# A change to a kernel

A Trainium2 kernel in raw Bass. Each change is traced through the code before it is run; then its result is given, and at the end why.

## The inputs

The reference program's inputs, by name, type and shape:

~~~text
L0_attn_x: float32 [2, 512, 256]
L0_attn_w_qkv: float32 [768, 256]
L0_attn_b_qkv: float32 [768]
L0_attn_w_out: float32 [256, 256]
L0_attn_b_out: float32 [256]
L0_ffn_router_w: float32 [8, 256]
L0_ffn_w1: float32 [8, 256, 128]
L0_ffn_w2: float32 [8, 256, 128]
L0_ffn_w3: float32 [8, 128, 256]
L1_attn_W_qkv: float32 [8192, 256]
L1_attn_W_z: float32 [4096, 256]
L1_attn_W_b: float32 [32, 256]
L1_attn_W_a: float32 [32, 256]
L1_attn_conv_w: float32 [8192, 1, 4]
L1_attn_dt_bias: float32 [32]
L1_attn_A_log: float32 [32]
L1_attn_norm_w: float32 [128]
L1_attn_W_out: float32 [256, 4096]
L1_ffn_Wsh_up: float32 [2, 256, 128]
L1_ffn_Wsh_down: float32 [2, 128, 256]
L1_ffn_Wrt_up: float32 [16, 256, 128]
L1_ffn_Wrt_down: float32 [16, 128, 256]
L1_ffn_W_router: float32 [256, 16]
~~~

## The kernel

This version passes the check below. Parts that the changes do not touch are left out, as marked.

~~~python
from contextlib import ExitStack
from itertools import islice
import numpy as np
import concourse.bass as bass
from concourse import mybir
F32 = mybir.dt.float32
BF16 = mybir.dt.bfloat16
F16 = mybir.dt.float16
F32R = mybir.dt.float32r
U32 = mybir.dt.uint32
ALU = mybir.AluOpType
ACT = mybir.ActivationFunctionType
AX = mybir.AxisListType
D = 256
NT = 8
# ... lines 16 to 26 stand in the diff
    c[:, C_ID:C_ID + 128] = np.eye(128)
    sel = c[:, C_SEL:C_SEL + 128]
# ... lines 29 to 32 left out
    def below(wd):
        bi, bj = i[:, None] // wd, i[None, :] // wd
        return np.eye(128) - 1.0 * ((bi == bj + 1) & (bj % 2 == 0))
    c[:, C_X1:C_X1 + 128] = below(1)
    c[:, C_Y1:C_Y1 + 128] = below(1).T
# ... lines 38 to 44 stand in the diff
PV_AT = {x: n + 1 for n, x in enumerate(x for x in STEPS if x[2] != 3)}
RANK = {
# ... lines 47 to 68 left out
class Part:
    def __init__(self, label, eng, cost, after, rank, takes):
        self.label, self.eng, self.cost, self.after, self.rank, self.takes = label, eng, cost, after, rank, takes
# ... lines 72 to 78 stand in the diff
        before = []
        for n, (eng, cost, *after) in enumerate(parts):
            after = set(before + [a for a in after if a])
            p = self.parts[label, eng] = Part(label, eng, cost, after,
                                              rank + RANK.get(label[0], {}).get(eng, 0.0), int(takes) if n == 0 else 0)
            before = [(label, eng)]
        p.gives = gives
    def arrange(self):
# ... lines 87 to 99 left out
        while ready:
            first = None
# ... lines 102 to 130 left out
def plan_experts0(P):
# ... lines 132 to 134 left out
    for k in range(16):
        e, b = divmod(k, 2)
        rank = -100 + 2 * k
        old = [(("exd", *divmod(k - 3, 2), q), "PE") for q in range(2)] if k > 2 else []
        x, y = ("exg", e, b), ("exv", e, b)
        P.add(x, rank, ("PE", 1.72), ("ACT", 0.62, *old), takes=True, gives=x)
        P.add(y, rank + 1, ("PE", 1.72), ("DVE", 0.69, (x, "ACT")), takes=True, gives=y)
        for q in range(2):
            z = "exd", e, b, q
            P.add(z, rank + 2, ("PE", 0.86, (y, "DVE")), ("DVE", 0.96, (("exd", e - 1, b, q), "DVE") if e else (("tp", 2), "DVE")),
                  takes=True, gives=z)
    for b in range(2):
        P.add(("g0", b), -60, ("ACT", 1.7, *[(("exd", 7, b, q), "DVE") for q in range(2)], (("g0", 0), "ACT") if b else None))
def plan_softmax0(P):
    P.add(("stack", 0), -300, ("SP", 20.0))
    P.add(("stack", 1), -300, ("SP", 26.0, (("stack", 0), "SP")))
# ... lines 151 to 160 left out
    for n, x in enumerate(STEPS):
        b, g, j = x
        part, no, rank = (4 - j) / 4, 4 * b + g, -190 + 80 * b + n % 16
        back = STEPS[n - 3] if n > 2 else None
        for k in range(2):
            before = ("sc", *x, 0) if k else ("sc", *STEPS[n - 1], 1) if n else None
            P.add(("sc", *x, k), rank, ("PE", 0.22 * part + 0.2, (("max", b), "SP"), before and (before, "PE")),
                  ("ACT", 0.2 + 0.83 * part, back and (("pv", *back), "PE"), before and (before, "ACT")), takes=2,
                  gives=("sc", *x, k))
# ... lines 170 to 177 left out
def plan_rows0(P):
# ... lines 179 to 187 left out
    for n in range(NT):
        b = n // 4
        old = [(("ln1", n - 1), e) for e in ("PE", "ACT", "DVE")] if n else [None] * 3
# ... lines 191 to 195 left out
    end = ("op", NT - 1), "DVE"
    for h in range(2):
# ... lines 198 to 206 stand in the diff
    for b in range(2):
        P.add(("gt", b), -9, ("PE", 1.48, *ready(b), (("spg",), "POOL")), ("ACT", 0.6), takes=True, gives=("gt", b))
# ... lines 209 to 215 left out
    P.add(("crow",), -9, ("PE", 0.44, (("pre", 3), "DVE")), ("ACT", 0.5), ("SP", 2.5), takes=True)
    P.parts[("crow",), "ACT"].gives = ("crow",)
# ... lines 218 to 224 stand in the diff
    for k, (what, b) in enumerate((("ck", 0), ("ck", 1), ("cq", 0), ("cq", 1))):
        to = old if what == "cq" else (("kn", h - 1, b), "PE") if h else None
# ... lines 227 to 233 left out
    for b in range(2):
        P.add(("KT", h, b), rank[8 + b], ("PE", 0.44, (("kns", h, b), "ACT")), ("ACT", 0.6, old), takes=True,
              gives=("KT", h, b))
def plan_values(P, h):
    rank = [4 * h - 2 + k / 3 for k in range(12)]
# ... lines 239 to 259 left out
def plan_inverse(P, u):
    h, rank = u // 4, u - 2
# ... lines 262 to 273 left out
    P.add(("x1", u), rank + 0.4, ("PE", 0.22, (("pl", u), "POOL"), (("cc", 1), "POOL")), ("DVE", 0.68, earlier(3, "r", "PE")), takes=True,
          gives=("x1", u))
    last = ("x1", u), "DVE"
    for k in LEVELS:
        rank += 0.35
        P.add(("a", u, k), rank + 0.4, ("PE", 0.12, last), ("DVE", 0.41, earlier(1, "b", "PE", k), (("cc", 2), "POOL")), takes=True,
              gives=("a", u, k))
        P.add(("b", u, k), rank + 0.4, ("PE", 0.24, (("a", u, k), "DVE"), (("py", u), "POOL")), ("ACT", 0.6), takes=True,
              gives=("b", u, k))
        last = ("b", u, k), "ACT"
    P.add(("r", u), rank + 0.5, ("PE", 0.45, last), ("DVE", 0.68, earlier(1, "w", "PE")), takes=True, gives=("r", u))
    P.add(("c", u), rank + 0.6, ("PE", 0.22, (("r", u), "DVE")), ("DVE", 0.68, earlier(1, "w", "PE")), takes=True,
          gives=("c", u))
    P.add(("w", u), rank + 0.7, ("PE", 0.22, (("c", u), "DVE")),
          ("DVE", 0.68, earlier(2, "so", "PE", 0), earlier(2, "so", "PE", 1)), takes=True, gives=("w", u))
def plan_state(P, u):
    (h, i), rank = divmod(u, 4), u + 0.5
    for b in range(2):
        old = (("so", u - 1, b), "DVE") if u else None
        if i:
            right = ("KS", u, b), "DVE"
            P.add(("KS", u, b), rank, ("PE", 0.87, old),
                  ("DVE", 0.69, (("Vt", h, b, i // 2), "ACT"), (("U", u - 1, b), "PE")), ("ACT", 0.75), takes=True,
                  gives=("KS", u, b))
        else:
            right = ("Vt", h, b, 0), "ACT"
# ... lines 300 to 306 stand in the diff
          ("POOL", 1.2, (("on", u - 2), "DVE") if u > 1 else None))
    gates = [(("Zt", h, (4 * b + i) // 2 * 2), "DVE") for b in range(2)]
    P.add(("on", u), rank + 0.4, ("DVE", 1.38, (("sq", u), "POOL"), *gates))
    P.add(("ot", u), rank + 0.5, ("PE", 0.44, (("on", u), "DVE")), ("ACT", 0.6, (("y", u - 1), "PE") if u else None),
          takes=True, gives=("ot", u))
    P.add(("y", u), rank + 0.6, ("PE", 1.72, (("ot", u), "ACT"), (("fWO", h), "POOL")), ("DVE", 0.69, (("cc", 3), "POOL") if u < 4 else None),
# ... lines 313 to 330 stand in the diff
    plan_experts0(P)
# ... lines 332 to 337 left out
            plan_fetches(P, h)
# ... lines 339 to 346 stand in the diff
for _eng in ORDER1:
# ... lines 348 to 383 left out
class Lane:
    def __init__(self, eng):
        self.eng, self.past = eng, {}
    def wait_ge(self, sem, value):
        if self.past.get(sem.name, 0) < value:
            self.past[sem.name] = value
            self.eng.wait_ge(sem, value)
def cols(u):
    h, i = u // 4, u % 4
    return [(32 * (4 * b + i) + 2 * h + v) for b in range(2) for v in range(2)]
def build(nc, A, out):
    with ExitStack() as ctx:
        def sem(name):
            return ctx.enter_context(nc.semaphore(name))
        def sb(name, shape, dt=F32, scope=None):
            return (scope or ctx).enter_context(nc.sbuf_tensor(name, shape, dt))
        ps = ctx.enter_context(nc.psum_tensor("ps", [128, 8, 512], F32))
        s_full = [sem("s_full%d" % b) for b in range(8)]
        s_free = [sem("s_free%d" % b) for b in range(8)]
        def full(*key):
            b, n = BANKS.place[key]
            return s_full[b], n
        def done(*key):
            b, n = BANKS.place[key]
            return s_free[b], n
        def bank(*key):
            return BANKS.place[key][0]
# ... lines 411 to 417 left out
        cst = sb("cst", [128, C_END])
        xt = sb("xt", [128, NT, D])
        xnT, XH = twins("xnT", "XH", [128, 2, 1024])
        x0 = ExitStack()
# ... lines 422 to 424 left out
        st = sb("st", [128, NT, D])
        facc = sb("facc", [128, NT, D])
        small = sb("small", [128, 640])
        s8 = sb("s8", [128, 3, NT, 16])
        mx8 = sb("mx8", [128, NT, 8])
# ... lines 430 to 436 stand in the diff
        cw = sb("cw", [128, HK, 4, 4])
        cb = sb("cb", [128, 2, 128], BF16)
# ... lines 439 to 448 left out
        KS = sb("KS", [128, 8, 1024], F32R, scope=sc)
# ... lines 450 to 455 left out
        hT0 = sb("hT", [128, 3, 512], scope=sc)
# ... lines 457 to 466 left out
        rB = sb("rB", [128, 2, 512], scope=sc)
        sc.close()
# ... lines 469 to 474 stand in the diff
        WV, WVl = twins("WV", "WVl", [128, 2, 2, 512])
# ... lines 476 to 480 left out
        KT = sb("KT", [128, 3, NT, 128])
# ... lines 482 to 502 left out
        O = sb("O", [128, 2, 4, 128])
# ... lines 504 to 514 stand in the diff
        mh = small[:, 536:544]
        so, ro = (small[:, a:a + 8].rearrange("p (s l) -> p s l", s=2) for a in (544, 552))
# ... lines 517 to 537 left out
        stats, mv, rs, eps = small[:, 0:48], small[:, 48:64], small[:, 64:72], small[:, 80:81]
        lnmv = mv.rearrange("p (n t) -> p n t", t=2)
# ... lines 540 to 545 stand in the diff
        s_lg, s_ld = sem("s_lg"), sem("s_ld")
        d_max = [sem("d_max%d" % b) for b in range(2)]
# ... lines 548 to 554 stand in the diff
        s_hWK, s_hWV, s_hup = sem("s_hWK"), sem("s_hWV"), sem("s_hup")
        s_sWK, s_sWV, s_sup = sem("s_sWK"), sem("s_sWV"), sem("s_sup")
        s_rel, s_lag, s_E = sem("s_rel"), sem("s_lag"), sem("s_E")
        s_ln = [sem("s_ln%d" % n) for n in range(2)]
        s_root = [sem("s_root%d" % n) for n in range(2)]
# ... lines 560 to 566 stand in the diff
        s_dd, s_da, s_const, s_y0 = sem("s_dd"), sem("s_da"), sem("s_const"), sem("s_yacc0")
        s_raw, s_tap, s_sqk, s_rk, s_rn, s_th, s_wo = (sem(n) for n in (
            "s_raw", "s_tap", "s_sqk", "s_rk", "s_rn", "s_th", "s_wo"))
        s_m, s_mh, s_lt, s_y1, s_ml = (sem(n) for n in ("s_m", "s_mh", "s_lt", "s_y1", "s_ml"))
        s_rh, s_d2, s_sqo, s_r0, s_ro, s_on = (sem(n) for n in ("s_rh", "s_d2", "s_sqo", "s_r0", "s_ro", "s_on"))
        s_fs, s_fm, s_fx = sem("s_fs"), sem("s_fm"), sem("s_fx")
# ... lines 573 to 576 left out
        def conv_tile(x):
            kind, h = x[:2]
# ... lines 579 to 586 left out
        def run_sync(sp):
# ... lines 588 to 623 left out
            def fetch_up(e):
                sp.dma_start(up[:, e % 2], chunked(A["up"][e])).then_inc(d_up[e % 2], 16)
                sp.dma_start(dn_w[:, e % 2], A["down"][e]).then_inc(d_up[e % 2], 16)
            fetch(WK, "WK", 0, d_WK)
            fetch(WK, "WK", 1, d_WK)
            for x in ORDER1["SP"]:
                what, h = x[0], x[-1]
                if what == "max":
                    b = x[1]
                    w.wait_ge(*done("tn", b))
                    sp.dma_start(rowmax[b], MT[:, 512 * b:512 * b + 512].bitcast(F32)).then_inc(d_max[b], 16)
                    src = rowmax[b].rearrange("(g r k) n -> r k g n", r=2, k=2)
                    w.wait_ge(d_max[b], 16)
                    for r in range(2):
                        sp.dma_start(QS[64 * r + 48:64 * r + 50, :, 512 * b:512 * b + 512].bitcast(F32),
                                     src[r]).then_inc(d_maxq[b], 16)
                elif what in ("fWV", "fWO", "fup") and h < 2:
# ... lines 641 to 643 left out
                    elif what == "fWO":
                        fetch(WO, "WO", h, d_WO)
# ... lines 646 to 651 stand in the diff
                    w.wait_ge(d_crow, 16)
                elif what == "row":
                    if h >= RCS:
                        w.wait_ge(s_E, nth("ACT", "dec", h - RCS))
                    p0 = 32 * (h % 4) + 2 * (h // 4)
                    src = crow.rearrange("(b c) t -> b c t", b=2)[:, p0:p0 + 2, :]
                    for b in range(2):
                        sp.dma_start(RC[:, h % RCS, 2 * b:2 * b + 2, :],
                                     src[b].unsqueeze(0).broadcast_to((128, 2, 128))).then_inc(d_row[h % RCS], 16)
# ... lines 661 to 670 left out
                        w.wait_ge(*full("Zt", h - 2, n))
                    fetch(WV, "WV", h, d_WV)
# ... lines 673 to 687 stand in the diff
            def enter(*key):
                for s, n in room(*key):
                    w.wait_ge(s, n)
                return bank(*key)
# ... lines 692 to 697 left out
            def signal(m, *key):
                m.then_inc(full(*key)[0], 1)
# ... lines 700 to 732 left out
            for x in ORDER1["PE"]:
# ... lines 734 to 905 left out
                elif what == "dn":
                    e, b, q = x[1:]
                    bk = enter(*x)
                    w.wait_ge(*done("up", e, b))
# ... lines 910 to 915 stand in the diff
                    h, i = u // 4, u % 4
                    bk = enter(*x)
# ... lines 918 to 1039 left out
        def run_vector(dve):
            w = Lane(dve)
            def leave(m, *key):
                m.then_inc(done(*key)[0], 1)
# ... lines 1044 to 1069 left out
            def gates(layer, E_, c):
                st_ = s_top[layer]
                t, g = s8[:, 1, :, 0:E_], gate[:, :, 0:E_]
                io = iota[:, 0:E_].unsqueeze(1).broadcast_to((128, NT, E_))
                w.wait_ge(st_, c)
                w.wait_ge(d_cst, 16)
                dve.tensor_tensor(g, io, wide(top_i[:, :, 0], E_), ALU.is_equal).then_inc(st_, 1)
                w.wait_ge(st_, c + 1)
                dve.tensor_tensor(g, g, wide(top_w[:, :, 0], E_), ALU.mult).then_inc(st_, 1)
                dve.tensor_tensor(t, io, wide(top_i[:, :, 1], E_), ALU.is_equal).then_inc(st_, 1)
                w.wait_ge(st_, c + 3)
                dve.tensor_tensor(t, t, wide(top_w[:, :, 1], E_), ALU.mult).then_inc(st_, 1)
                w.wait_ge(st_, c + 4)
                dve.tensor_tensor(g, g, t, ALU.add).then_inc(st_, 1)
            def softmax_of_two():
                st_ = s_top[0]
                w.wait_ge(s_topx[0], 1)
                dve.tensor_scalar(top_r, top_d, 1.0, None, ALU.add).then_inc(st_, 1)
                w.wait_ge(st_, 5)
                dve.reciprocal(top_w[:, :, 0], top_r).then_inc(st_, 1)
                w.wait_ge(st_, 6)
                dve.tensor_tensor(top_w[:, :, 1], top_d, top_w[:, :, 0], ALU.mult).then_inc(st_, 1)
            def top2_of_all(lg, E_):
                st_ = s_top[1]
                w.wait_ge(s_topx[1], 1)
                dve.tensor_reduce(top_s, lg, AX.X, ALU.add).then_inc(st_, 1)
                w.wait_ge(st_, 3)
                dve.reciprocal(top_s, top_s).then_inc(st_, 1)
                w.wait_ge(st_, 4)
                dve.tensor_tensor(lg, lg, wide(top_s, E_), ALU.mult).then_inc(st_, 1)
# ... lines 1100 to 1106 stand in the diff
                m = dve.bn_stats(stats[:, 6 * n:6 * n + 6], xt[:, n, :])
            m.then_inc(s_ln[0], 1)
# ... lines 1109 to 1133 left out
            for x in ORDER1["DVE"]:
# ... lines 1135 to 1297 left out
                elif what == "dn":
                    e, b, q = x[1:]
# ... lines 1300 to 1318 stand in the diff
                    def both(k):
                        return g4[:, :, k, :].unsqueeze(2).broadcast_to((128, 2, 2, 128))
# ... lines 1321 to 1323 left out
                    w.wait_ge(s_E, nth("ACT", "dec", u))
                    if what == "gram":
                        if u > 1:
                            w.wait_ge(s_ml, nth("POOL", "py", u - 2))
                        dve.tensor_tensor(v22(M[:, u % 2]), both(0), v22(E[:, :, 0:128]), ALU.mult).then_inc(s_m, 1)
# ... lines 1329 to 1369 left out
                elif what == "KS":
                    u, b = x[1:]
                    h, i = u // 4, u % 4
                    n, cc, bk = 4 * b + i, cols(u), bank(*x)
                    w.wait_ge(s_dd, 13)
# ... lines 1375 to 1383 left out
                elif what == "so":
                    u, b = x[1:]
                    i, cc, bk = u % 4, cols(u), bank(*x)
                    w.wait_ge(*full(*x))
                    if u:
# ... lines 1389 to 1394 stand in the diff
                            dve.scalar_tensor_tensor(out=S[:, b, v, :], in0=S[:, b, v, :], scalar=DC[:, cl:cl + 1],
                                                     in1=src, op0=ALU.mult, op1=ALU.add)
# ... lines 1397 to 1399 left out
                    if i:
                        w.wait_ge(*done("KS", u, b))
# ... lines 1402 to 1427 left out
        def run_scalar(act):
            w = Lane(act)
            def leave(m, *key):
                m.then_inc(done(*key)[0], 1)
# ... lines 1432 to 1448 left out
            for x in ORDER1["ACT"]:
# ... lines 1450 to 1601 left out
                elif what == "U":
                    u, b = x[1:]
                    cc, bk = cols(u), bank(*x)
# ... lines 1605 to 1623 left out
                elif what == "ot":
                    u = x[1]
                    w.wait_ge(*full(*x))
# ... lines 1627 to 1635 stand in the diff
                pool.memset(KS[p0:p0 + 32].bitcast(F32), 1.0).then_inc(s_ones, 1)
                pool.memset(QS[p0:p0 + 32].bitcast(F32), 0.0).then_inc(s_ones, 1)
# ... lines 1638 to 1640 left out
            pool.tensor_copy(idh, ident).then_inc(s_c0, 1)
# ... lines 1642 to 1663 left out
            for x in ORDER1["POOL"]:
# ... lines 1665 to 1674 left out
                elif x[0] == "am":
                    b, g = x[1:]
                    w.wait_ge(*done("ov", b, g))
                    pool.tensor_tensor(aT[:, g, 512 * b:512 * b + 512], OT[:, g % 2, :], rB[:, g % 2, :],
                                       ALU.mult).then_inc(s_aT, 1)
                elif x[0] == "nrm":
# ... lines 1681 to 1683 left out
                    pool.tensor_scalar(rb, lnmv[:, 4 * b:4 * b + 4, 1], 1.0, 1e-5, ALU.mult, ALU.add).then_inc(
# ... lines 1685 to 1687 left out
                elif x == ("cc", 1):
                    w.wait_ge(s_x1, NT)
                    pool.memset(E[:, :, 0:1], 0.0).then_inc(s_const, 1)
                    pool.tensor_copy(id16[:], ident).then_inc(s_const, 1)
                elif x == ("cc", 2):
                    for k in LEVELS:
                        pool.tensor_copy(ZL[:, k - 2], idb).then_inc(s_const, 1)
                    pool.tensor_scalar(idk[:], ident, RS, 0.0, ALU.mult, ALU.add).then_inc(s_const, 1)
# ... lines 1696 to 1702 stand in the diff
                    w.wait_ge(s_sqk, 4 * nth("ACT", *x))
# ... lines 1704 to 1706 left out
                    pool.tensor_tensor(rb, ss[:, 4 * b:4 * b + 4], mh[:, 0:4], ALU.pow).then_inc(s_rk, 1)
                    w.wait_ge(s_rk, at)
                    pool.tensor_scalar(rb, rb, 1e12, None, ALU.min).then_inc(s_rn, 1)
                elif x[0] == "dec":
# ... lines 1711 to 1715 left out
                    w.wait_ge(s_dd, 9)
                    pool.tensor_tensor(rc.rearrange("p (b v) t -> p b v t", b=2), rc.rearrange("p (b v) t -> p b v t", b=2),
                                       bias.unsqueeze(3).broadcast_to((128, 2, 2, 128)), ALU.add).then_inc(s_rel, 1)
# ... lines 1719 to 1732 left out
                elif x[0] == "py":
# ... lines 1734 to 1737 left out
                    pool.tensor_tensor(xy(u, 1), LT[:, u % 3], spread4(cst[:, C_Y1:C_Y1 + 128]), ALU.mult).then_inc(s_y1, 1)
                    pool.tensor_tensor(ML[:, u % 3], M[:, u % 2], MH[:, u % 2], ALU.subtract).then_inc(s_ml, 1)
                elif x[0] == "sq":
# ... lines 1741 to 1745 left out
                    pool.tensor_scalar(ro[:, u % 2], so[:, u % 2], 1.0 / 128, 1e-6, ALU.mult, ALU.add).then_inc(s_r0, 1)
# ... lines 1747 to 1751 left out
                    split_WK(x[1])
                elif x[0] == "fWV":
# ... lines 1754 to 1765 stand in the diff
            run_sync(eng)
# ... lines 1767 to 1778 left out
def lay_out(I):
    f = np.float32
    I = {k: np.asarray(v) for k, v in I.items()}
# ... lines 1782 to 1800 left out
    a["w1"], a["w2"], a["w3"] = I["L0_ffn_w1"], I["L0_ffn_w2"], I["L0_ffn_w3"]
    a["wab"] = np.concatenate([I["L1_ffn_W_router"], I["L1_attn_W_b"].T, I["L1_attn_W_a"].T], 1)
# ... lines 1803 to 1810 stand in the diff
                        for h in range(HK)])
    a["WV"] = np.stack([np.concatenate([wt[:, 4096 + 256 * h:4352 + 256 * h], wz[:, 256 * h:256 * h + 256]], 1)
# ... lines 1813 to 1820 left out
def kernel(**inputs):
# ... lines 1822 to 1825 left out
    A = {k: nc.dram_tensor("in_" + k, a.shape, mybir.dt.from_np(a.dtype), kind="ExternalInput").ap()
# ... lines 1827 to 1831 left out
~~~

## The check

Each version is built for the chip and then run in the instruction-level simulator with its race detector on. The run must end, and the outputs must be finite and agree with the reference within bounds. A version can fail by a data race, a semaphore race, a deadlock, NaN or inf, wrong values, a read of memory that it has not written, or a refusal by the build. The simulator fills memory that was never written with NaN and refuses most reads of bytes that still belong to an earlier tile.

## Change 1, to the kernel above

~~~diff
--- before.py
+++ after.py
@@ -16,11 +16,14 @@
 C_ID, C_SEL, C_U, C_ONE, C_X1, C_Y1, C_LV = 0, 128, 256, 384, 512, 640, 768
 LEVELS = range(2, 8)
 C_IO = C_LV + 6 * 64
-C_END = C_IO + 16
+C_P = C_IO + 32
+C_END = C_P + 1
 HK = 16
 NU = 4 * HK
 RS = 1024.0
 RCS = 2
+TILES = 2 * 1024 // 128 + 15
+GROUPS = (TILES + 3) // 4
 def constants():
     i = np.arange(128)
     c = np.zeros((128, C_END), np.float32)
@@ -38,7 +41,8 @@
     for k in LEVELS:
         wd = 1 << (k - 1)
         c[:, C_LV + 64 * (k - 2):C_LV + 64 * (k - 1)] = below(wd)[:, i // wd % 2 == 0]
-    c[:, C_IO:C_IO + 16] = np.arange(16)[None, :]
+    c[:, C_IO:C_IO + 32] = np.arange(32)[None, :]
+    c[:, C_P] = i
     return c
 STEPS = [(b, g, j) for b in range(2) for g in range(4) for j in range(4)]
 STEP = {x: n for n, x in enumerate(STEPS)}
@@ -72,7 +76,7 @@
         self.gives, self.left, self.due = None, len(after), 0.0
 class Plan:
     GRAIN = 0.140
-    DELAY = {"PE": 0.22, "DVE": 0.1, "ACT": 0.12, "POOL": 0.15, "SP": 0.1}
+    DELAY = {"PE": 0.22, "DVE": 0.1, "ACT": 0.12, "POOL": 0.15, "SP": 0.1, "DMA": 0.1}
     def __init__(self):
         self.parts = {}
     def add(self, label, rank, *parts, takes=False, gives=None):
@@ -198,9 +202,10 @@
         P.add(("fWV", h), -8 + 4 * h, ("SP", 4.5, (("pv", 1, 3, 3), "PE")), ("POOL", 3.8))
         P.add(("fWO", h), -6 + 4 * h, ("SP", 3.0, (("pv", 1, 3, 3), "PE")), ("POOL", 0.7))
         P.add(("fup", h), -7 + 4 * h, ("SP", 3.0, end), ("POOL", 1.0))
+    P.add(("xs",), -9, ("SP", 6.0, end))
     P.add(("cc", 1), -9, ("POOL", 0.6, end))
     P.add(("cc", 2), -8, ("POOL", 4.5, (("cc", 1), "POOL")))
-    P.add(("cc", 3), -7, ("POOL", 1.5, (("cc", 2), "POOL"), (("ln1", NT - 1), "PE")))
+    P.add(("cc", 3), -7, ("POOL", 1.5, (("cc", 2), "POOL"), (("xs",), "SP"), (("ln1", NT - 1), "PE")))
 def ready(b):
     return [(("ln1", 4 * b + 3), "DVE"), (("pv", 1, 3, 3), "PE")]
 def plan_prologue(P):
@@ -218,7 +223,7 @@
     P.add(("pre", 4), -9, ("DVE", 1.6, (("cum",), "PE")), ("ACT", 3.0), gives=("cum",))
     P.add(("pre", 5), -9, ("DVE", 0.6, (("pre", 4), "ACT")))
     P.add(("top", 1), -4, ("DVE", 1.5, (("rt1",), "DVE")), ("ACT", 1.6))
-    P.add(("top", 2), -4, ("DVE", 5.0, (("top", 1), "ACT")))
+    P.add(("top", 2), -4, ("DVE", 4.5, (("top", 1), "ACT")))
 def plan_keys(P, h):
     old = (("y", 4 * (h - 3) + 3), "PE") if h > 2 else None
     rank = [4 * h - 6 + 0.4 * k for k in range(11)]
@@ -300,7 +305,7 @@
         P.add(("U", u, b), rank + 0.1, ("PE", 0.44, (("w", u), "DVE"), right),
               ("ACT", 1.15, (("so", u - 1, b), "PE") if u else None), takes=True, gives=("U", u, b))
         P.add(("so", u, b), rank + 0.2, ("PE", 0.87, (("U", u, b), "ACT"), (("pt", u), "DVE")),
-              ("DVE", 1.1, old, (("KS", u, b), "ACT") if i else None, (("ot", u - 2), "PE") if u > 1 else None), takes=True,
+              ("DVE", 1.1, old, (("KS", u, b), "ACT") if i else None, (("ot", u - 2), "PE") if u > 1 else (("cnt",), "DVE")), takes=True,
               gives=("so", u, b))
     P.add(("sq", u), rank + 0.3,
           ("ACT", 2.0, (("so", u, 0), "DVE"), (("so", u, 1), "DVE"), (("sq", u - 2), "POOL") if u > 1 else None),
@@ -313,18 +318,45 @@
           takes=True, gives=("y", u))
 def plan_expert(P, e):
     for b in range(2):
-        rank = -2 + (2 * e + b) * 66 / 36
+        rank = -2 + (2 * e + b) * 0.5
         to = (("dn", *divmod(2 * e + b - 1, 2), 1), "PE") if e + b else None
         P.add(("up", e, b), rank, ("PE", 1.48, (("fup", e), "POOL"), (("ln1", NT - 1), "DVE")), ("ACT", 3.16, to), takes=True,
               gives=("up", e, b))
         for q in range(2):
             x = "dn", e, b, q
-            P.add(x, rank + 0.3, ("PE", 0.86, (("up", e, b), "ACT")), ("DVE", 0.96, (("top", 2), "DVE") if e > 1 else None,
-                                                                   (("dn", e - 1, b, q), "DVE") if e else None),
+            P.add(x, rank + 0.3, ("PE", 0.86, (("up", e, b), "ACT")), ("DVE", 0.96, (("dn", e - 1, b, q), "DVE") if e else None),
                   takes=True, gives=x)
-    if e < 16:
-        P.add(("fup", e + 2), rank, ("SP", 3.0, *[(("dn", e, b, q), "PE") for b in range(2) for q in range(2)]),
-              ("POOL", 1.0))
+def plan_routed(P):
+    P.add(("cnt",), -3.5, ("PE", 1.6, (("top", 2), "DVE")), ("DVE", 5.5), takes=True, gives=("cnt",))
+    for n in range(NT):
+        P.add(("sx", n), -3 + n / 8, ("POOL", 3.0, (("cnt",), "DVE")))
+    shared = [(("dn", e, b, q), "PE") for e in range(2) for b in range(2) for q in range(2)]
+    for g in range(GROUPS):
+        rank = 1 + 5.5 * g
+        tiles = range(4 * g, min(4 * g + 4, TILES))
+        for t in tiles:
+            old = [(("sd", g - 1, t % 4 // 2), "PE")] if g else shared + [(("pre", 5), "DVE"), (("crow",), "SP")]
+            P.add(("sw", t), rank, ("POOL", 1.5, (("cnt",), "DVE"), *old), ("DMA", 2.5))
+        rows = [(("ss", g - 1), "SP")] if g else [(("sx", n), "POOL") for n in range(NT)]
+        P.add(("sg", g), rank, ("SP", 4.5, *rows))
+        P.add(("sT", g), rank, ("PE", 0.9, (("sg", g), "SP")), ("ACT", 1.15, (("su", g - 1), "PE") if g else None), takes=2,
+              gives=("sT", g))
+        old = [(("sd", g - 1, q), "PE") for q in range(2)] if g else shared
+        P.add(("su", g), rank + 0.2, ("PE", 1.85, (("sT", g), "ACT"), *[(("sw", t), "DMA") for t in tiles]),
+              ("ACT", 3.16, *old), takes=True, gives=("su", g))
+        for q in range(2):
+            P.add(("sd", g, q), rank + 0.4, ("PE", 0.95, (("su", g), "ACT")), ("DVE", 0.69), takes=True, gives=("sd", g, q))
+        P.add(("ss", g), rank + 0.5, ("SP", 4.5, (("sd", g, 0), "DVE"), (("sd", g, 1), "DVE")))
+    rank = 1 + 5.5 * GROUPS
+    P.add(("xb",), rank, ("SP", 4.5, (("ss", GROUPS - 1), "SP")))
+    for n in range(NT):
+        P.add(("cb", n), rank + 0.1 * n, ("POOL", 3.0, (("ss", GROUPS - 1), "SP"), (("cb", n - 4), "DVE") if n > 3 else None),
+              ("DMA", 2.5), ("DVE", 0.9))
+    for b in range(2):
+        P.add(("fs", b), rank + 1, ("ACT", 3.2, *[(("cb", n), "DVE") for n in range(4 * b, 4 * b + 4)]))
+    for i in range(4):
+        P.add(("fin", i), NU + 2, ("DVE", 1.4, (("y", NU - 4 + i), "DVE"), (("xb",), "SP"), *[(("fs", b), "ACT") for b in range(2)]),
+              ("SP", 0.5))
 def order1():
     P = Plan()
     plan_prologue(P)
@@ -339,8 +371,9 @@
     for u in range(NU):
         plan_inverse(P, u)
         plan_state(P, u)
-    for e in range(18):
+    for e in range(2):
         plan_expert(P, e)
+    plan_routed(P)
     return P.arrange()
 ORDER1, BANKS1 = order1()
 NTH = {}
@@ -430,7 +463,7 @@
         ix8 = sb("ix8", [128, NT, 8], U32)
         gate = sb("gate", [128, NT, 16])
         ident = cst[:, C_ID:C_ID + 128]
-        iota = cst[:, C_IO:C_IO + 16]
+        iota, iota32, lane = cst[:, C_IO:C_IO + 16], cst[:, C_IO:C_IO + 32], cst[:, C_P:C_P + 1]
         wab, wabl = twins("wab", "wabl", [128, 2, 80])
         rows = sb("rows", [128, 64])
         nwc = sb("nwc", [128, 1])
@@ -469,6 +502,9 @@
         spread = nc.dram_tensor("spread", (2, 512, 1024), F32, kind="Internal").ap()
         rowmax = nc.dram_tensor("rowmax", (2, 32, 512), F32, kind="Internal").ap()
         crow = nc.dram_tensor("crow", (256, 128), F32, kind="Internal").ap()
+        x1d = nc.dram_tensor("x1d", (1024, D), F32, kind="Internal").ap()
+        rows_in = nc.dram_tensor("rows_in", (512 * GROUPS, D), F32, kind="Internal").ap()
+        rows_out = nc.dram_tensor("rows_out", (512 * GROUPS, D), F32, kind="Internal").ap()
         dec = sb("dec", [128, 8, 256])
         beta, logd, cum, Dt, Dp, DC, bE, cumb = (dec[:, k, :] for k in range(8))
         dtb, alg = rows[:, 0:32], rows[:, 32:64]
@@ -504,11 +540,20 @@
         QO = sb("QSc", [128, 4, 128])
         OGT = sb("OGT", [128, 4, 128])
         sq = sb("sq", [128, 2, 128])
+        x0 = ExitStack()
+        wt3 = sb("wt3", [128, 3, 512], scope=x0)
+        x0.close()
         up, upl = twins("up", "upl", [128, 2, 2, 128])
         uph = sb("uph", [128, 2, 2, 128], F32R)
         dn_w = sb("dn_w", [128, 2, D])
+        wtile = [wt3[:, k, :] for k in range(3)] + [dec[:, 0:2, :].rearrange("p k c -> p (k c)")]
         hT = sb("hT1", [128, 512])
-        yacc = st
+        yacc = xt
+        rowt = st[:, 0:4, :]
+        XS = st[:, 4:8, :].rearrange("p n d -> p (n d)").rearrange("p (c t) -> p c t", c=2)
+        posi = sb("posi", [128, 2, NT], U32)
+        rowi = sb("rowi", [128, 32], U32)
+        Of = O[:].rearrange("p a l t -> p (a l t)")
         GT = O[:].rearrange("p a l t -> p (a l t)")[0:80, :]
         GA = PT[:].rearrange("p a l t -> p (a l t)")[:, 0:640].rearrange("p (n e) -> p n e", n=NT)
         ss, rn = small[:, 512:520], small[:, 520:528]
@@ -540,6 +585,8 @@
         top_w = small[:, 104:120].rearrange("p (n t) -> p n t", t=2)
         top_i = small[:, 120:136].rearrange("p (n t) -> p n t", t=2)
         top_d, top_r, top_s = small[:, 136:144], small[:, 144:152], small[:, 96:104]
+        pos = small[:, 120:136].rearrange("p (k n) -> p k n", k=2)
+        n_tiles, first, last_, owner = small[:, 560:576], small[:, 576:592], small[:, 592:608], small[:, 608:640]
         d_cst, d_x, d_qk, d_v, d_moe, d_out0 = (sem("d_" + n) for n in ("cst", "x", "qk", "v", "moe", "out0"))
         d_spread = {(q, k): sem("d_spread%d%d" % (q, k)) for q in range(2) for k in range(2)}
         d_stack = [sem("d_stack%d" % b) for b in range(2)]
@@ -548,7 +595,10 @@
         d_maxq = [sem("d_maxq%d" % b) for b in range(2)]
         d_l1 = sem("d_l1")
         d_WK, d_WV, d_WO, d_up = ([sem("d_%s%d" % (n, p)) for p in range(2)] for n in ("WK", "WV", "WO", "up"))
-        d_y = sem("d_y")
+        d_y, d_xs, d_xb, d_sx, d_rows, d_res = (sem("d_" + n) for n in ("y", "xs", "xb", "sx", "rows", "res"))
+        d_wt = [sem("d_wt%d" % k) for k in range(4)]
+        d_cb = [sem("d_cb%d" % k) for k in range(4)]
+        s_cnt, s_pos, s_cb = sem("s_cnt"), sem("s_pos"), sem("s_cb")
         d_crow, s_crow = sem("d_crow"), sem("s_crow")
         d_row = [sem("d_row%d" % p) for p in range(RCS)]
         s_xh, s_gh, s_gs = sem("s_xh"), sem("s_gh"), sem("s_gs")
@@ -560,7 +610,7 @@
         s_xn = [sem("s_xn%d" % n) for n in range(2)]
         s_top = [sem("s_top%d" % n) for n in range(2)]
         s_topx = [sem("s_topx%d" % n) for n in range(2)]
-        TOP = (12, 14)
+        TOP = (12,)
         s_ones, s_hi = sem("s_ones"), sem("s_hi")
         s_neg, s_c0 = sem("s_neg"), sem("s_c0")
         s_g0, s_mask, s_pv, s_aT, s_og, s_x1 = (sem(n) for n in ("s_g0", "s_mask", "s_pv", "s_aT", "s_og", "s_x1"))
@@ -646,6 +696,31 @@
                     else:
                         w.wait_ge(s_x1, NT)
                         fetch_up(h)
+                elif what == "xs":
+                    w.wait_ge(s_x1, NT)
+                    sp.dma_start(x1d.rearrange("(n p) d -> p n d", p=128), xt[:]).then_inc(d_xs, 16)
+                elif what == "sg":
+                    if h:
+                        w.wait_ge(d_res, 16 * h)
+                    else:
+                        w.wait_ge(d_sx, 16 * 2 * NT)
+                        for n in range(NT):
+                            w.wait_ge(*full("ln1", n))
+                    sp.dma_start(rowt, rows_in[512 * h:512 * h + 512].rearrange("(k p) d -> p k d", p=128)).then_inc(d_rows, 16)
+                elif what == "ss":
+                    for q in range(2):
+                        w.wait_ge(*done("sd", h, q))
+                    sp.dma_start(rows_out[512 * h:512 * h + 512].rearrange("(k p) d -> p k d", p=128), rowt).then_inc(d_res, 16)
+                elif what == "xb":
+                    w.wait_ge(d_xs, 16)
+                    w.wait_ge(d_res, 16 * GROUPS)
+                    w.wait_ge(*full("su", GROUPS - 1))
+                    sp.dma_start(st[:], x1d.rearrange("(n p) d -> p n d", p=128)).then_inc(d_xb, 16)
+                elif what == "fin":
+                    for b in range(2):
+                        n = 4 * b + h
+                        w.wait_ge(s_fx, 2 * h + b + 1)
+                        sp.dma_start(out.rearrange("(n p) d -> p n d", p=128)[:, n, :], st[:, n, :]).then_inc(d_y, 16)
                 elif what == "crow":
                     w.wait_ge(*done("crow"))
                     sp.dma_start(crow.rearrange("(k c) t -> c k t", c=128), RC[:, RCS - 1, 0:2, :]).then_inc(d_crow, 16)
@@ -673,15 +748,6 @@
                 elif what == "fWO":
                     w.wait_ge(*full("y", 4 * (h - 2) + 3))
                     fetch(WO, "WO", h, d_WO)
-                elif what == "fup":
-                    for b in range(2):
-                        w.wait_ge(*full("up", h - 2, b))
-                        w.wait_ge(*full("dn", h - 2, b, 0))
-                        w.wait_ge(*full("dn", h - 2, b, 1))
-                    fetch_up(h)
-            for n in range(NT):
-                w.wait_ge(s_fx, n + 1)
-                sp.dma_start(out.rearrange("(n p) d -> p n d", p=128)[:, n, :], xt[:, n, :]).then_inc(d_y, 16)
             w.wait_ge(d_y, 16 * NT)
         def run_tensor(pe):
             w = Lane(pe)
@@ -910,6 +976,47 @@
                     for n in (2 * q, 2 * q + 1):
                         m = pe.matmul(ps[:, bk, 256 * (n % 2):256 * (n % 2) + 256], hT[:, 128 * n:128 * n + 128],
                                       dn_w[:, e % 2, :], start=True, stop=True)
+                    signal(m, *x)
+                elif what == "cnt":
+                    bk = enter(*x)
+                    w.wait_ge(s_cnt, 2)
+                    chosen = gate[:].rearrange("p n e -> p (n e)")
+                    pe.matmul(ps[:, bk, 0:128], cst[:, C_U:C_U + 128], chosen, start=True, stop=False, skip_group_check=True)
+                    for n in range(NT - 1):
+                        pe.matmul(ps[:, bk, 16 * n + 16:128].rearrange("p (n e) -> p n e", e=16), cst[:, C_ONE:C_ONE + 128],
+                                  gate[:, n:n + 1, :].broadcast_to((128, NT - 1 - n, 16)), start=False, stop=n == NT - 2,
+                                  skip_group_check=True)
+                    for n in range(NT):
+                        m = pe.matmul(ps[:, bk, 128:144], cst[:, C_ONE:C_ONE + 128], gate[:, n, :], start=n == 0,
+                                      stop=n == NT - 1)
+                    signal(m, *x)
+                elif what == "sT":
+                    g = x[1]
+                    bk = enter(*x)
+                    w.wait_ge(d_rows, 16 * g + 16)
+                    for c in range(2):
+                        for k in range(4):
+                            m = pe.transpose(ps[:, bk + c, 128 * k:128 * k + 128], rowt[:, k, 128 * c:128 * c + 128], ident)
+                    signal(m, *x)
+                elif what == "su":
+                    g = x[1]
+                    bk = enter(*x)
+                    w.wait_ge(*done("sT", g))
+                    for t in range(4 * g, min(4 * g + 4, TILES)):
+                        k = t % 4
+                        w.wait_ge(d_wt[k], 16 * g + 16)
+                        for c in range(2):
+                            m = pe.matmul(ps[:, bk, 128 * k:128 * k + 128], wtile[k][:, 128 * c:128 * c + 128],
+                                          XS[:, c, 128 * k:128 * k + 128], start=c == 0, stop=c == 1)
+                    signal(m, *x)
+                elif what == "sd":
+                    g, q = x[1:]
+                    bk = enter(*x)
+                    w.wait_ge(*done("su", g))
+                    for t in range(4 * g + 2 * q, min(4 * g + 2 * q + 2, TILES)):
+                        k = t % 4
+                        m = pe.matmul(ps[:, bk, 256 * (k % 2):256 * (k % 2) + 256], hT[:, 128 * k:128 * k + 128],
+                                      wtile[k][:, 256:512], start=True, stop=True)
                     signal(m, *x)
                 elif what == "gram":
                     u = x[1]
@@ -1100,7 +1207,49 @@
                 w.wait_ge(st_, 5)
                 best_two(1, lg, 5)
                 dve.tensor_copy(top_w, mx8[:, :, 0:2]).then_inc(st_, 1)
-                gates(1, E_, 9)
+                w.wait_ge(st_, 8)
+                io = iota.unsqueeze(1).unsqueeze(1).broadcast_to((128, 2, NT, 16))
+                dve.tensor_tensor(s8[:, 1:3], io, top_i.rearrange("p n k -> p k n").unsqueeze(3).broadcast_to(
+                    (128, 2, NT, 16)), ALU.is_equal).then_inc(s_cnt, 1)
+                w.wait_ge(s_cnt, 1)
+                dve.tensor_tensor(gate[:], s8[:, 1], s8[:, 2], ALU.add).then_inc(s_cnt, 1)
+            def places():
+                bk = bank("cnt")
+                upto = ps[:, bk, 0:128].rearrange("p (n e) -> p n e", e=16)
+                total = ps[:, bk, 128:144]
+                a = Of[:, 0:128].rearrange("p (e j) -> p e j", e=16)
+                below_ = Of[:, 128:384].rearrange("p (e f) -> p e f", e=16)
+                ended = Of[:, 512:1024].rearrange("p (t e) -> p t e", e=16)
+                w.wait_ge(*full("cnt"))
+                dve.scalar_tensor_tensor(out=a, in0=total.unsqueeze(2).broadcast_to((128, 16, 8)), scalar=1.0 / 128,
+                                         in1=iota[:, 0:8].unsqueeze(1).broadcast_to((128, 16, 8)), op0=ALU.mult,
+                                         op1=ALU.is_gt).then_inc(s_pos, 1)
+                dve.tensor_tensor(below_, iota.unsqueeze(1).broadcast_to((128, 16, 16)),
+                                  iota.unsqueeze(2).broadcast_to((128, 16, 16)), ALU.is_lt).then_inc(s_pos, 1)
+                w.wait_ge(s_pos, 1)
+                dve.tensor_reduce(n_tiles, a, AX.X, ALU.add).then_inc(s_pos, 1)
+                w.wait_ge(s_pos, 3)
+                dve.tensor_tensor(below_, below_, n_tiles.unsqueeze(1).broadcast_to((128, 16, 16)), ALU.mult).then_inc(s_pos, 1)
+                w.wait_ge(s_pos, 4)
+                dve.tensor_reduce(first, below_, AX.X, ALU.add).then_inc(s_pos, 1)
+                w.wait_ge(s_pos, 5)
+                dve.tensor_tensor(last_, first, n_tiles, ALU.add).then_inc(s_pos, 1)
+                leave(dve.scalar_tensor_tensor(out=s8[:, 0], in0=first.unsqueeze(1).broadcast_to((128, NT, 16)), scalar=128.0,
+                                               in1=upto, op0=ALU.mult, op1=ALU.add), "cnt")
+                w.wait_ge(*done("cnt"))
+                dve.tensor_tensor(s8[:, 1:3], s8[:, 1:3], s8[:, 0:1].broadcast_to((128, 2, NT, 16)), ALU.mult).then_inc(s_pos, 1)
+                w.wait_ge(s_pos, 7)
+                dve.tensor_reduce(pos, s8[:, 1:3], AX.X, ALU.add).then_inc(s_pos, 1)
+                w.wait_ge(s_pos, 8)
+                dve.tensor_scalar(posi[:], pos, -1.0, None, ALU.add).then_inc(s_pos, 1)
+                dve.tensor_tensor(ended, last_.unsqueeze(1).broadcast_to((128, 32, 16)),
+                                  iota32.unsqueeze(2).broadcast_to((128, 32, 16)), ALU.is_le).then_inc(s_pos, 1)
+                w.wait_ge(s_pos, 10)
+                dve.tensor_reduce(owner, ended, AX.X, ALU.add).then_inc(s_pos, 1)
+                w.wait_ge(s_pos, 11)
+                dve.tensor_scalar(owner, owner, 15.0, 128.0, ALU.min, ALU.mult).then_inc(s_pos, 1)
+                w.wait_ge(s_pos, 12)
+                dve.tensor_scalar(rowi[:], owner, lane, None, ALU.add).then_inc(s_pos, 1)
             dve.memset(eps, 1e-5).then_inc(s_ln[0], 1)
             w.wait_ge(d_x, 16)
             for n in range(NT):
@@ -1300,19 +1449,40 @@
                     w.wait_ge(*full(*x))
                     if e:
                         w.wait_ge(*done("dn", e - 1, b, q))
-                    if e > 1:
-                        w.wait_ge(s_top[1], TOP[1])
                     for k in range(2):
                         n = 4 * b + 2 * q + k
                         src = ps[:, bank(*x), 256 * k:256 * k + 256]
                         if e == 0:
                             m = dve.tensor_scalar(facc[:, n, :], src, 1.0, None, ALU.mult)
-                        elif e == 1:
+                        else:
                             m = dve.tensor_tensor(facc[:, n, :], src, facc[:, n, :], ALU.add)
-                        else:
-                            m = dve.scalar_tensor_tensor(out=facc[:, n, :], in0=src, scalar=gate[:, n, e - 2:e - 1],
-                                                         in1=facc[:, n, :], op0=ALU.mult, op1=ALU.add)
                     leave(m, *x)
+                elif what == "cnt":
+                    places()
+                elif what == "sd":
+                    g, q = x[1:]
+                    w.wait_ge(*full(*x))
+                    m = dve.tensor_copy(rowt[:, 2 * q:2 * q + 2, :], ps[:, bank(*x), :].rearrange("p (k d) -> p k d", k=2))
+                    leave(m, *x)
+                elif what == "cb":
+                    n = x[1]
+                    w.wait_ge(d_cb[n % 4], 32 * (n // 4 + 1))
+                    w.wait_ge(*done("dn", 1, n // 4, n % 4 // 2))
+                    for k in range(2):
+                        w.wait_ge(s_cb, 2 * n + k)
+                        dve.scalar_tensor_tensor(out=facc[:, n, :], in0=wtile[n % 4][:, 256 * k:256 * k + 256],
+                                                 scalar=top_w[:, n, k:k + 1], in1=facc[:, n, :], op0=ALU.mult,
+                                                 op1=ALU.add).then_inc(s_cb, 1)
+                elif what == "fin":
+                    i = x[1]
+                    w.wait_ge(*done("y", NU - 4 + i))
+                    w.wait_ge(d_xb, 16)
+                    w.wait_ge(s_fs, 2)
+                    for n in (i, 4 + i):
+                        dve.tensor_tensor(yacc[:, n, :], facc[:, n, :], yacc[:, n, :], ALU.mult).then_inc(s_fm, 1)
+                    for k, n in enumerate((i, 4 + i)):
+                        w.wait_ge(s_fm, 2 * i + k + 1)
+                        dve.tensor_tensor(st[:, n, :], st[:, n, :], yacc[:, n, :], ALU.add).then_inc(s_fx, 1)
                 elif what in ("gram", "pt"):
                     u = x[1]
                     g4 = ps[:, bank("gram", u), :].rearrange("p (b k t) -> p b k t", b=2, k=2)
@@ -1389,6 +1559,8 @@
                         w.wait_ge(*done("so", u - 1, b))
                     if u > 1:
                         w.wait_ge(*full("ot", u - 2))
+                    else:
+                        w.wait_ge(s_pos, 13)
                     for v in range(2):
                         cl, src = cc[2 * b + v], ps[:, bk, 128 * v:128 * v + 128]
                         if i:
@@ -1627,9 +1799,26 @@
                     if u:
                         w.wait_ge(*full("y", u - 1))
                     leave(act.activation(OGT[:], q4(bank(*x)), ACT.Copy), *x)
-            for n in range(NT):
-                w.wait_ge(*done("dn", 17, n // 4, n % 4 // 2))
-                act.activation(facc[:, n, :], facc[:, n, :], ACT.Silu).then_inc(s_fs, 1)
+                elif what == "sT":
+                    g = x[1]
+                    w.wait_ge(*full(*x))
+                    if g:
+                        w.wait_ge(*full("su", g - 1))
+                    leave(act.activation(XS, ps[:, bank(*x):bank(*x) + 2, :], ACT.Copy), *x)
+                elif what == "su":
+                    g = x[1]
+                    w.wait_ge(*full(*x))
+                    for q in range(2):
+                        if g:
+                            w.wait_ge(*full("sd", g - 1, q))
+                        else:
+                            w.wait_ge(*full("dn", 1, 1, q))
+                    n = 128 * (min(4 * g + 4, TILES) - 4 * g)
+                    leave(act.activation(hT[:, 0:n], ps[:, bank(*x), 0:n], ACT.Gelu), *x)
+                elif what == "fs":
+                    b = x[1]
+                    w.wait_ge(s_cb, 8 * b + 8)
+                    act.activation(facc[:, 4 * b:4 * b + 4, :], facc[:, 4 * b:4 * b + 4, :], ACT.Silu).then_inc(s_fs, 1)
         def run_gpsimd(pool):
             w = Lane(pool)
             for p0 in (32, 96):
@@ -1696,7 +1885,41 @@
                 elif x == ("cc", 3):
                     for n in range(NT):
                         w.wait_ge(*full("ln1", n))
+                    w.wait_ge(d_xs, 16)
                     pool.memset(yacc[:], 0.0).then_inc(s_y0, 1)
+                elif x[0] == "sx":
+                    n = x[1]
+                    w.wait_ge(s_pos, 9)
+                    for k in range(2):
+                        pool.indirect_dma_start(rows_in, bass.IndirectOffsetOnAxis(ap=posi[:, k, n:n + 1], axis=0),
+                                                st[:, n, :], None).then_inc(d_sx, 16)
+                elif x[0] == "sw":
+                    t = x[1]
+                    g, k = divmod(t, 4)
+                    w.wait_ge(s_pos, 13)
+                    if g:
+                        w.wait_ge(*full("sd", g - 1, k // 2))
+                    else:
+                        for e in range(2):
+                            for b in range(2):
+                                for q in range(2):
+                                    w.wait_ge(*full("dn", e, b, q))
+                        w.wait_ge(s_dd, 13)
+                        w.wait_ge(*done("crow"))
+                        w.wait_ge(*done("cum"))
+                    pool.indirect_dma_start(wtile[k], None, A["ud"], bass.IndirectOffsetOnAxis(ap=rowi[:, t:t + 1], axis=0)
+                                            ).then_inc(d_wt[k], 16)
+                elif x[0] == "cb":
+                    n = x[1]
+                    w.wait_ge(d_res, 16 * GROUPS)
+                    if n > 3:
+                        w.wait_ge(s_cb, 2 * n - 6)
+                    else:
+                        for q in range(2):
+                            w.wait_ge(*full("sd", GROUPS - 1, q))
+                    for k in range(2):
+                        pool.indirect_dma_start(wtile[n % 4][:, 256 * k:256 * k + 256], None, rows_out,
+                                                bass.IndirectOffsetOnAxis(ap=posi[:, k, n:n + 1], axis=0)).then_inc(d_cb[n % 4], 16)
                 elif x[0] == "kn":
                     h, b = x[1:]
                     rb, at = rn[:, 4 * b:4 * b + 4], nth("POOL", *x)
@@ -1754,12 +1977,6 @@
                     split_WV(x[1])
                 elif x[0] == "fup":
                     split_up(x[1])
-            for n in range(NT):
-                w.wait_ge(s_fs, n + 1)
-                w.wait_ge(*done("y", NU - 4 + n % 4))
-                pool.tensor_tensor(facc[:, n, :], facc[:, n, :], yacc[:, n, :], ALU.mult).then_inc(s_fm, 1)
-                w.wait_ge(s_fm, n + 1)
-                pool.tensor_tensor(xt[:, n, :], xt[:, n, :], facc[:, n, :], ALU.add).then_inc(s_fx, 1)
         block = ctx.enter_context(nc.Block())
         @block.sync
         def _(eng):
@@ -1803,8 +2020,9 @@
     a["rows"] = np.broadcast_to(np.concatenate([I["L1_attn_dt_bias"], I["L1_attn_A_log"]]),
                                 (128, 64))
     a["nw"] = I["L1_attn_norm_w"].reshape(128, 1)
-    a["up"] = np.concatenate([I["L1_ffn_Wsh_up"], I["L1_ffn_Wrt_up"]], 0)
-    a["down"] = np.concatenate([I["L1_ffn_Wsh_down"], I["L1_ffn_Wrt_down"]], 0)
+    a["up"], a["down"] = I["L1_ffn_Wsh_up"], I["L1_ffn_Wsh_down"]
+    up = I["L1_ffn_Wrt_up"]
+    a["ud"] = np.concatenate([up[:, 0:128], up[:, 128:256], I["L1_ffn_Wrt_down"]], 2).reshape(16 * 128, 512)
     wt = I["L1_attn_W_qkv"].T
     wz = I["L1_attn_W_z"].T
     a["WK"] = np.stack([np.concatenate([wt[:, 128 * h:128 * h + 128], wt[:, 2048 + 128 * h:2176 + 128 * h]], 1)
~~~

### Trace

1. Hunks in order.
- Constants: `iota32`, `lane` (`C_P`), `TILES` = 16 + 15 = 31, `GROUPS` = 8.
- Plan: engine "DMA"; labels xs, cnt, sx, sw, sg, sT, su, sd, ss, xb, cb, fs, fin; `plan_expert` for e = 0, 1 only.
- DRAM: `x1d` [1024, 256]; `rows_in` and `rows_out` [4096, 256], Internal.
- SBUF: `wt3` in a scope closed at once, so `up`, `upl`, `uph`, `dn_w` are allocated after its release; `wtile[3]` = `dec[:, 0:2]`; `yacc` = `xt`; `rowt` = `st[:, 0:4]`; `XS` = `st[:, 4:8]`; `posi`, `rowi`; `Of` aliases `O`; `pos` aliases `top_i`.
- Semaphores: `d_xs`, `d_xb`, `d_sx`, `d_rows`, `d_res`, `d_wt`, `d_cb`, `s_cnt`, `s_pos`, `s_cb`; `TOP` = (12,).
- SP: xs, sg, ss, xb, fin; later fup and the tail stores removed.
- PE: cnt, sT, su, sd.
- DVE: one-hot `gate`, `places()`, sd, cb, fin; `so` waits on `s_pos` 13.
- ACT: sT, su, fs. POOL: sx, sw, cb; tail removed.
- Host: `ud` [2048, 512].

2. Accumulation in PE "cnt". One bank `bk`. The first matmul writes columns 0:128 with `start=True`. Seven more add into 16n+16:128 with `start=False`, the last with stop. Then the totals group writes 128:144 with `start=n == 0`. The Trainium skill (PSUM — Partial Sum Buffer) states that a first matmul clears the written-bits over the whole bank but leaves the data. The first group has finished by then, so `upto` keeps its values; n = 1..7 add onto columns that n = 0 set. Both groups give the intended counts.

3. `s_pos` by hand. Increments: a 1, `below_` 2, `n_tiles` 3, product 4, `first` 5, `last_` 6, the `leave` instruction goes to `done("cnt")`, product 7, `pos` 8, `posi` 9, `ended` 10, `owner` 11, min/mult 12, `rowi` 13. Waits 9 (sx) and 13 (sw, so) match. `ended` reads `last_` (6) after the wait for 8. `top_i` is read at `s_cnt` 1 and overwritten as `pos` after `full("cnt")`, which follows `s_cnt` 2. `w.wait_ge(st_, 8)` depends on `best_two`, whose lines are left out. Each DVE instruction takes at most one PSUM input.

4. What sx writes. `pos` = 128·first[e] + upto, `posi` = pos − 1. With an inclusive count, expert e occupies rows 128·first[e] to 128·first[e] + total[e] − 1. The sixteen scatters write 8 × 2 × 128 = 2048 rows. The tiles used number at most 31, so the highest index is at most 31·128 − 1 = 3967. `rows_in` has 4096 rows. At least 2048 rows get no write on any routing, and rows 3968 to 4095 never get one. The padding at the end of each expert's last tile is also unwritten unless total[e] is a multiple of 128.

5. Source of sx: `st[:, n, :]`. Does `st` hold the normalised rows? The ln1 lines are left out; sg waits on `full("ln1", n)` before overwriting `rowt`, which points to PE reading `st` there. This cannot be settled from the printed lines.

6. What sg reads. Is any row of `rows_in` filled before the plain load `sp.dma_start(rowt, rows_in[512*h:512*h+512]...)`? The name is new, so only the diff can write it, and its only writer is sx. No memset or zero-fill appears.
- g = 0: waits `d_sx` ≥ 256, the full count of all 16 scatters, then reads rows 0..511. Sixteen experts share 2048 picks, 128 on average; the first experts' tiles are exactly full only by coincidence. Padding rows come in as NaN fill.
- g = 4: rows 2048..2559, again partly padding.
- g = 7: rows 3584..4095, of which 3968..4095 are unwritten for certain.
So the load touches never-written DRAM, very probably at g = 0 and certainly by g = 7.

7. Where that data goes. sT runs `pe.transpose(..., rowt[:, k, ...], ident)` for all k in 0..3 with no trimming, so NaN rows enter TensorE and PSUM. ACT copies them to `XS`; su makes NaN columns; Gelu writes them to `hT`; sd gives NaN partitions in PSUM; DVE copies them to `rowt`; ss stores them to `rows_out`. cb gathers only rows named by `posi`, so if each NaN stayed within its token the output would be finite. The unwritten read and the NaN on the way remain.

8. Last group in PSUM. g = 7 has tiles 28, 29, 30. su and Gelu use n = 384 columns, which matches. sd with q = 1 runs `range(30, min(32, 31))`, writing only columns 0:256. The DVE `tensor_copy` reads `ps[:, bank, :]`, all 512 columns; 256:512 hold an earlier user's data, ordered by `enter`. Those rows are never gathered. This comes later than step 6.

9. `wt3` against `up` and `dn_w`. `wt3` is 6144 bytes per partition. `up` is 2048 bytes, `uph` and `dn_w` 2048 each, and `upl` comes from `twins`, left out. sw at g = 0 waits on `full("dn", e, b, q)` for all eight, and each dn follows `done("up", e, b)`, so every PE read of those weights has completed. `hT` reuse at su g = 0 waits on `full("dn", 1, 1, q)`. `wtile[3]` waits on `s_dd` 13, `done("crow")` and `done("cum")`; whether `beta` and `logd` have later readers lies in lines left out.

10. `rowt` and `wtile` rotation. sg(g) waits `d_res` ≥ 16g, one store in flight at a time. DVE sd(g) overwrites `rowt` after PE sd, which follows `done("su")`, `done("sT")` and the transposes. `d_wt[k]` ≥ 16g + 16 holds with one DMA per slot, since sw(t) waits `full("sd", g-1, k//2)`. `d_wt[3]` ends at 112 and is not awaited at g = 7. ACT sT overwrites `XS` after `full("su", g-1)`; for g = 0 it follows `d_sx` through sg. These counts agree.

11. cb and fin. POOL cb n = 4 waits `s_cb` ≥ 2, the two DVE reads of n = 0; n = 7 waits 8, the end of n = 3. `d_cb` ≥ 32 or 64 is the full pair. fs waits 8 and 16. xb waits `d_res` 128 and `full("su", 7)`, covering both halves of `st`. fin: `s_fm` and `s_fx` run 1..8 and SP waits 2h + b + 1. `memset(yacc)` on `xt` waits `d_xs` 16, which covers the spill.

12. Weighing. The semaphore counts close on the printed lines. The one finding certain on every schedule is step 6: `rows_in` is loaded whole while half of it has no writer. The question is the label: the read of never-written memory comes first, and the NaN fill reaching the transposes comes directly after it. If DRAM reads are not refused and intermediates are not tested for finiteness, the output could stay clean. A build refusal over the indirect DMAs, or a race in unseen aliasing, is possible but not shown. The forecast is a failure at the sg load or just behind it, with the NaN fill being what a DMA from unwritten DRAM is expected to surface.

Verdict before the run: it produces NaN or inf (chance of passing: 20 in 100).

### Result

The version produced NaN or inf.

~~~text
NonfiniteError: rows_in has 27648 nan elements, 21.09375%
~~~

## Trying a fix

Step 6 found it. The message's 27648 elements are 108 rows of 256, and 21.09375% of one 512-row load in "sg": padding rows that "sx" never writes. A repair must write all of `rows_in` before the scatters; a zero fill ahead of them covers every routing.

~~~diff
--- before.py
+++ after.py
@@ -330,5 +330,5 @@
     P.add(("cnt",), -3.5, ("PE", 1.6, (("top", 2), "DVE")), ("DVE", 5.5), takes=True, gives=("cnt",))
     for n in range(NT):
-        P.add(("sx", n), -3 + n / 8, ("POOL", 3.0, (("cnt",), "DVE")))
+        P.add(("sx", n), -3 + n / 8, ("POOL", 3.0, (("cnt",), "DVE"), (("xs",), "SP")))
     shared = [(("dn", e, b, q), "PE") for e in range(2) for b in range(2) for q in range(2)]
     for g in range(GROUPS):
@@ -700,4 +700,6 @@
                     w.wait_ge(s_x1, NT)
                     sp.dma_start(x1d.rearrange("(n p) d -> p n d", p=128), xt[:]).then_inc(d_xs, 16)
+                    sp.dma_start(rows_in.rearrange("(p k) d -> p (k d)", p=128),
+                                 A["blank"].rearrange("(p k) d -> p (k d)", p=128)).then_inc(d_xs, 16)
                 elif what == "sg":
                     if h:
@@ -713,5 +715,5 @@
                     sp.dma_start(rows_out[512 * h:512 * h + 512].rearrange("(k p) d -> p k d", p=128), rowt).then_inc(d_res, 16)
                 elif what == "xb":
-                    w.wait_ge(d_xs, 16)
+                    w.wait_ge(d_xs, 32)
                     w.wait_ge(d_res, 16 * GROUPS)
                     w.wait_ge(*full("su", GROUPS - 1))
@@ -1886,9 +1888,10 @@
                     for n in range(NT):
                         w.wait_ge(*full("ln1", n))
-                    w.wait_ge(d_xs, 16)
+                    w.wait_ge(d_xs, 32)
                     pool.memset(yacc[:], 0.0).then_inc(s_y0, 1)
                 elif x[0] == "sx":
                     n = x[1]
                     w.wait_ge(s_pos, 9)
+                    w.wait_ge(d_xs, 32)
                     for k in range(2):
                         pool.indirect_dma_start(rows_in, bass.IndirectOffsetOnAxis(ap=posi[:, k, n:n + 1], axis=0),
@@ -2022,4 +2025,5 @@
     a["nw"] = I["L1_attn_norm_w"].reshape(128, 1)
     a["up"], a["down"] = I["L1_ffn_Wsh_up"], I["L1_ffn_Wsh_down"]
+    a["blank"] = np.zeros((512 * GROUPS, 256), f)
     up = I["L1_ffn_Wrt_up"]
     a["ud"] = np.concatenate([up[:, 0:128], up[:, 128:256], I["L1_ffn_Wrt_down"]], 2).reshape(16 * 128, 512)
~~~

All 4096 rows hold zeros before any scatter, since "sx" waits for both DMAs on `d_xs`, whose total is 32; the other two waits ask for 32 as well. The plan places "xs" before "sx", so no cycle arises, and no SBUF or semaphore is added. The run stopped at a load of `rows_in`, so the transposes, weight gathers, combine and tail have yet to be tested; a hidden race or ordering fault there is the main risk. Chance of passing: 60 in 100.

The patched version passed the check.

The run confirms the zero fill ahead of the scatters (not run on a chip). It cures the fault and keeps the routing. "A repair must write all of `rows_in`" is too strong: rows 3968 to 4095 could be left out of the g = 7 load instead. Sharing `d_xs` makes `("cc", 3)` and "xb" wait for the fill too, though they need only the spill. The 512-column copy in "sd" at g = 7, q = 1 still moves leftovers and could be trimmed.

## Why change 1 failed

The deciding rule is the simulator's, read from the message: NaN in the loaded part of a DRAM tensor is reported at the load, even in rows that `cb` never gathers. Before the change no `rows_in` and no padded tile existed, so nothing was loaded from it.

On a chip the padding would be stale HBM bytes (not run). The Trainium skill (TensorE: Matmul & The Clock Gate) describes a transpose as a product with the identity; whether a NaN there would reach other tokens is unsettled.

The trace in hindsight. Steps 4 and 6 decided it, and they hold.

The result settles step 12's doubt: the load itself reports the NaN. Step 7's path through `sT`, `su` and `sd` with NaN was not run. The unwritten rows fit padding in an early group, likely g = 0; g = 7 would have at least 128 of them.

Step 8's 512-column copy at g = 7, q = 1 stands in the patched version, which passed, so the check does not count it as a fault.

Steps 3 (`best_two`), 4 (inclusive count), 5 (`st` contents), 8 (`enter` ordering) and 9 (`twins`, readers of `beta` and `logd`) rested on left-out lines; the pass of the patched version speaks for them without proving each alone.

To carry over. When a change fills a new Internal DRAM tensor by an indexed scatter and reads it back in whole tiles, count the rows written against the rows loaded. Either load only rows that have been written, or give the padding a writer that the load waits for; where that writer also covers rows that the scatter writes, the scatter must wait for its completion too.
